# A change to a kernel

A Trainium2 kernel in raw Bass. Each change is traced through the code before it is run; then its result is given, and at the end why.

## The inputs

The reference program's inputs, by name, type and shape:

~~~text
x: float32 [32, 128, 128]
ctx_768: float32 [32, 128, 96]
mask_BxS_bk0: bool [32, 128]
L0_xattn_Wq: float32 [128, 128]
L0_xattn_Wkv: float32 [256, 96]
L0_ffn_router_w: float32 [128, 8]
L0_ffn_router_b: float32 [8]
L0_ffn_w1: float32 [8, 128, 256]
L0_ffn_b1: float32 [8, 256]
L0_ffn_w2: float32 [8, 256, 128]
L0_ffn_b2: float32 [8, 128]
L1_xattn_w_q: float32 [128, 1024]
L1_xattn_w_k: float32 [96, 1024]
L1_xattn_w_v: float32 [96, 1024]
L1_xattn_w_out: float32 [1024, 128]
L1_xattn_b_out: float32 [128]
L1_ffn_w_router: float32 [16, 128]
L1_ffn_gate_up_proj: float32 [16, 128, 512]
L1_ffn_down_proj: float32 [16, 256, 128]
L1_ffn_w_gate: float32 [256, 128]
L1_ffn_w_up: float32 [256, 128]
L1_ffn_w_down: float32 [128, 256]
~~~

## The kernel

This version passes the check below. Parts that the changes do not touch are left out, as marked.

~~~python
import numpy as np
import concourse.bass as bass
from concourse import mybir
from contextlib import ExitStack
F32 = mybir.dt.float32
BF16 = mybir.dt.bfloat16
I32 = mybir.dt.int32
U8 = mybir.dt.uint8
ALU = mybir.AluOpType
ACT = mybir.ActivationFunctionType
AX = mybir.AxisListType
NB = 32
P = 128
DM = 128
# ... lines 15 to 25 left out
LAST = NB - 1
# ... lines 27 to 101 left out
    for use in (("lg", NQD - 2), ("pv", LAST), ("rank", NQD - 2), ("rT", NQD - 1), ("lg", NQD - 1),
                ("rank", NQD - 1), "cells"):
# ... lines 104 to 106 left out
def need(eng, sem, value):
    if isinstance(value, int) and value <= 0:
        return
    eng.wait_ge(sem, value)
# ... lines 111 to 150 left out
LOAD_WARM, FIRST_WARM, SCATTER_WARM = 8, 3, 20
# ... lines 152 to 163 left out
SUMS_AT = (30, 36, 49, 55)
FIRST_NORMS = {38: 0, 43: 1}
WEIGHTS_AT = 12
KVS = (2, 3, 4, 5, 6, 7, 0, 1)
NKV = len(KVS)
NSPILL = NKV - 2
LIGHT = NKV - 1
SPILLS = NSPILL // 2
def reloaded(n):
    return SPILLS + (n - 2) // 2 + 1
def ctx_load(n):
    return 16 * ((n - NKV) // 2 + 1)
NT1, TILES1 = NB + E1, NB + E1 - 1
ROUND_UP = 1.5 * 2 ** 23 * P
PAIRED = 4 * LAST - 1
def output_bank(k):
    return 1 if k >= PAIRED and k % 2 else 0
ZROW = E0 * CAPS
RING = 8
NSLOT = 4
W1 = 2 * DM + 2
# ... lines 185 to 190 stand in the diff
ZR = 4
NFILLS = 3
# ... lines 193 to 198 stand in the diff
    ctx = ExitStack()
    with ctx:
        def sb(name, shape, dt=F32):
            return ctx.enter_context(nc.sbuf_tensor(name, shape, dt))
        def sem(name):
            return ctx.enter_context(nc.semaphore(name))
        rows = sb("rows", [P, NB, W1])
        x = rows[:, :, DM:2 * DM]
        qpadf = rows[:, :, 0:DM].rearrange("p (u j) n -> p u j n", j=QH)
        ident = sb("ident", [P, P])
        identb = sb("identb", [P, P], BF16)
        cmx1 = [sb(f"cmxb{p}", [P, P], BF16) for p in range(2)]
        cT1 = [sb(f"cTb{p}", [P, P], BF16) for p in range(2)]
        sel4 = sb("sel4", [P, QH, P], BF16)
        hm4 = sb("hm4", [P, QH])
        mask8 = sb("mask8", [P, NB], U8)
        mask = sb("mask", [P, NB])
        mhalf = sb("mhalf", [P, NB])
        st1, st2 = [sb(f"st{n}q", [P, 2, 6]) for n in (1, 2)]
        mv1, mv2 = [sb(f"mv{n}q", [P, NB, 2]) for n in (1, 2)]
        ve1, ve2, rp1, rs1, rs2, nb1, nb2 = [sb(n, [P, NB]) for n in ("vea", "veb", "rpa", "rsa", "rsb", "nba", "nbb")]
# ... lines 220 to 237 left out
        with ExitStack() as front_only:
            def fsb(name, shape, dt=F32):
                return front_only.enter_context(nc.sbuf_tensor(name, shape, dt))
# ... lines 241 to 257 left out
        pT = [sb(f"pT{h}", [P, 2, QH, P]) for h in range(2)]
# ... lines 259 to 263 left out
        hT = [sb(f"hT{p}", [P, 2, 2 * P]) for p in range(2)]
        sg = [sb(f"sg{p}", [P, 2, P]) for p in range(2)]
# ... lines 266 to 268 left out
        wgu = sb("wgu", [DM, 2 * F1])
        wdn = sb("wdn", [P, 2, DM])
# ... lines 271 to 297 left out
        selq = sb("selq", RQ, BF16)
        bestq = sb("bestq", [P, 2 * QH])
        slotf = sb("slotf", [P, 2, 2 * QH])
        sumq, selsum = sb("sumq", [P, E0], BF16), sb("selsum", [P, E0], BF16)
        padded, upto1 = sb("padded", [P, E1]), sb("upto1", [P, E1 + 1])
        base1, end1 = upto1[:, 0:E1], upto1[:, 1:E1 + 1]
        tile_past = pT[0][0:1, :, :, :].rearrange("p r c n -> p (r c n)")[:, 0:NT1 * E1]\
            .rearrange("p (t e) -> p t e", e=E1)
        tef = sb("tef", [1, NT1])
        tei = sb("tei", [1, NT1], I32)
        zero = sb("zero", [P, ZR, W1])
        lgf, oh1f = [t[:, :, :].rearrange("p b e -> p (b e)") for t in (lg, oh1)]
        past_buf = sb("past", [1, TABLE0 * NCK])
        left, upto, within_t = [lgf[:, n * NCELL:(n + 1) * NCELL] for n in range(3)]
        cell, cells_of = lgf[:, 3 * NCELL:3 * NCELL + 1], lgf[0:1, 4 * NCELL:4 * NCELL + TABLE0]
        chunk_of, tile_row = [oh1f[0:1, n * TABLE0:(n + 1) * TABLE0] for n in range(2)]
        needed, tile_no, eights = cellc[:, 0:NCELL], cellc[:, NCELL:NCELL + 1], cellc[0:1, NCELL + 1:NCELL + 1 + NCK]
        wk96, wv96 = [rows[0:DC, n * NCH:(n + 1) * NCH, 0:DM] for n in range(2)]
        xs = [rows[:, 2 * NCH + r, 0:DM] for r in range(X0)]
        ysb = [rows[:, 2 * NCH + X0 + r, 0:DM] for r in range(Y0)]
        xs1 = [rows[:, r, :] for r in range(XRING)]
        stage = [qT[r // 2][:, 4 * (r % 2):4 * (r % 2) + 4, :].rearrange("p c n -> p (c n)") for r in range(DEEP)]
# ... lines 320 to 325 stand in the diff
        gu = sb("gu", [DM, E1, 2 * F1])
        xna0 = gu[:, 0:NB * DM // (2 * F1), :].rearrange("p e f -> p (e f)").rearrange("p (b d) -> p b d", b=NB)
        w1r = gu[:, 8:13, :].rearrange("p e f -> p (e f)")[:, 0:E0 * W0].rearrange("p (e f) -> p e f", e=E0)
        dn = sb("dn", [P, E1, 2, DM])
        xnFT = dn[:, :, :, :].rearrange("p e c d -> p (e c) d")
        b2r = dn[:, 0:E0 // 2, :, :].rearrange("p e c d -> p (e c) d")
        w2r = dn[:, E0:2 * E0, :, :]
        qTqb = [dn[:, E0 // 2 + p, :, :].rearrange("p c d -> p (c d)").bitcast(BF16) for p in range(2)]
        buf0 = nc.dram_tensor("buf0", (ZROW, DM), F32, kind="Internal").ap()
        eo0 = nc.dram_tensor("eo0", (ZROW + P + TABLE0 * P, DM), F32, kind="Internal").ap()
        buf1 = nc.dram_tensor("buf1", (NT1 * P, W1), F32, kind="Internal").ap()
        kept = nc.dram_tensor("kept", (NSPILL, P, NCH * P), F32, kind="Internal").ap()
        keptv = nc.dram_tensor("keptv", (NSPILL, 2, P, NH * (D1 + 1)), BF16, kind="Internal").ap()
        out_rows = out.rearrange("p b d -> (p b) d")
        sf = ctx.enter_context(nc.psum_tensor("sf", [P, 4, 512], F32))
        mf = ctx.enter_context(nc.psum_tensor("mf", [P, 2, 512], F32))
        of = ctx.enter_context(nc.psum_tensor("of", [P, 512], F32))
        jf = ctx.enter_context(nc.psum_tensor("jf", [P, 512], F32))
        bank = [sf[:, n, :] for n in range(4)] + [mf[:, n, :] for n in range(2)] + [of[:, :]]
        cf0, cf = sf[:, 0, 0:P // 2].bitcast(BF16), mf[:, 0, 0:P // 2].bitcast(BF16)
        S1, M1p, J1 = sf[:, 0:2, :], mf, [sf[:, 2, :], sf[:, 3, :], jf[:, :]]
# ... lines 347 to 352 stand in the diff
        masked, scored = sem("masked"), sem("scored")
        x_in = [sem(f"x_in{n}") for n in range(QH)]
        x_rest = sem("x_rest")
        ctxq_in = [sem(f"ctxq_in{p}") for p in range(2)]
        st1_done, mv1_done, st2_done, mv2_done, root1, root2 = [sem(n) for n in (
            "st1_done", "mv1_done", "st2_done", "mv2_done", "root1", "root2")]
        xq_done, xn2_done = sem("xq_done"), sem("xn2_done")
        j_full, j_free, o_full, o_free = [sem(n) for n in ("j_full", "j_free", "o_full", "o_free")]
        sf_full, expf_done, mf_full, maxf_done, cf_full, cf_done = [sem(n) for n in (
            "sf_full", "expf_done", "mf_full", "maxf_done", "cf_full", "cf_done")]
        qpadf_done, qpadfb_done, qpad_clear = sem("qpadf_done"), sem("qpadfb_done"), sem("qpad_clear")
        qpadf_in, qpadfb_in = [[sem(f"{n}_in{p}") for p in range(2)] for n in ("qpadf", "qpadfb")]
        xf_done = sem("xf_done")
        vq_clear = sem("vq_clear")
        const_done = sem("const_done")
        zeroed = [sem(f"zeroed{n}") for n in range(2)]
        zero_loaded, cleared = sem("zero_loaded"), sem("cleared")
        rt = sem("rt")
        odds_done = sem("odds_done")
        sel_ready, rank_ready = sem("sel_ready"), sem("rank_ready")
        slots_ready = sem("slots_ready")
# ... lines 374 to 376 left out
        class Moe:
            def __init__(self, n):
# ... lines 379 to 395 left out
                self.sg_done = sem("sg_done")
                self.sh_done = sem("sh_done")
                self.sy_full = sem("sy_full")
                self.sy_done = sem("sy_done")
        M0, M1 = Moe(0), Moe(1)
# ... lines 401 to 425 left out
        with nc.Block(no_gpsimd_drain=True) as block:
            NLATER, NEXPERTS, NWEIGHTS, NPADS = 16 * 11, 16 * 2 * EPARTS, 16 * 6, 16 * QH
            @block.sync
            def _(sp):
# ... lines 430 to 458 left out
                def background(b):
# ... lines 460 to 462 left out
                    if b == EPARTS + 2:
                        load(((wgu, "wgu"), (wdn, "wdn")), M1.w_in)
# ... lines 465 to 591 left out
            def _(pool):
# ... lines 593 to 613 left out
                def rstd_first(n):
                    c, done = slice(n * QH, (n + 1) * QH), 2 + 5 * (n - 1)
                    pool.wait_ge(mv1_done, first_stats((n + 1) * QH - 1))
                    nc.gpsimd.tensor_scalar(ve1[:, c], mv1[:, c, 1], EPS, None, ALU.add).then_inc(root1, 1)
# ... lines 618 to 625 left out
                def rstd_second(n):
                    c = slice(n * QH, (n + 1) * QH)
                    pool.wait_ge(mv2_done, (n + 1) * QH)
                    nc.gpsimd.tensor_scalar(ve2[:, c], mv2[:, c, 1], EPS, None, ALU.add).then_inc(root2, 1)
# ... lines 630 to 711 left out
                def low_halves(b, h):
                    for n in range(2):
# ... lines 714 to 717 left out
                        nc.gpsimd.tensor_tensor(pl[h][:, :, c, :], pT[h][:, :, c, :], ph[h][:, :, c, :], ALU.subtract)\
                            .then_inc(L1.pl_done, 1)
                def attention():
# ... lines 721 to 728 left out
                    def bias(t):
                        pool.wait_ge(L1.xn_ready, t + 1)
                        nc.gpsimd.tensor_tensor(x[:, t, :], x[:, t, :], bo1[:, :], ALU.add).then_inc(L1.biased, 1)
# ... lines 732 to 785 left out
                for b in range(NB):
                    if b == 0 or b == NSLOT:
                        pool.wait_ge(slots_ready, NROUNDS + 1 + b // NSLOT)
                    pool.wait_ge(M1.sy_done, b + 1)
# ... lines 790 to 803 left out
            def _(pe):
                pe.wait_ge(const_done, 1)
                def warm(n, to=of):
                    for _ in range(n):
                        nc.tensor.matmul(to[:, :], ones[:, :], ones[:, :].unsqueeze(1).broadcast_to([P, QH, P]), start=True, stop=True)
                warm(NWARM, bank[3])
                def fill_front(what, n):
                    p = n % 2
                    if (what, n) == ("k", 0):
                        pe.wait_ge(k_loaded, 16)
                        pe.wait_ge(ctxq_in[0], 16)
                        nc.tensor.matmul(of[:, :], wk0[:, :], ctxq[0][:, :], start=True, stop=True).then_inc(o_full, 1)
# ... lines 816 to 821 left out
                    if what == "xT":
                        if n > 0:
                            pe.wait_ge(xq_done, (n + 1) * QH)
                        for u in range(QH):
                            if n == 0:
                                pe.wait_ge(xq_done, u + 1)
                            last = nc.tensor.transpose(jf[:, u * P:(u + 1) * P], xq[p][:, u, :], ident[:, :])
                    elif what == "q":
                        pe.wait_ge(j_free, J_USE["xT", n] + 1)
                        last = nc.tensor.matmul(jf[:, :], wq0[:, :], xqT[:, :], start=True, stop=True)
                    elif what == "k":
                        pe.wait_ge(ctxq_in[p], 16 * (n // 2 + 1))
                        last = nc.tensor.matmul(jf[:, :], wk0[:, :], ctxq[p][:, :], start=True, stop=True)
                    else:
                        pe.wait_ge(ctxq_in[p], 16 * (n // 2 + 1))
                        for u in range(QH):
                            last = nc.tensor.matmul(jf[:, u * P:(u + 1) * P], ctxq[p][:, u * P:(u + 1) * P], wv0[:, :],
# ... lines 839 to 883 left out
                def values(b):
# ... lines 885 to 888 left out
                    for j in range(QH):
                        for c in range(QH):
                            h = QH * c + j
                            last = nc.tensor.matmul(of[32 * c:32 * c + 32, j * P:(j + 1) * P], vq[q % 2][:, u, h, :],
                                                    pTf[p][:, h, :], start=True, stop=True)
                    last.then_inc(o_full, 1)
                def logits_front(n):
# ... lines 896 to 898 left out
                    for u in range(QH):
                        last = nc.tensor.matmul(of[:, u * E0:(u + 1) * E0], xrTq[:, u * P:(u + 1) * P], rw[0][:, :],
# ... lines 901 to 907 left out
                def rank_front(r):
# ... lines 909 to 912 left out
                    nc.tensor.matmul(of[:, 0:nb * E0], tri[:, :], flat, start=True, stop=False)
                    for j in range(1, nb):
                        nc.tensor.matmul(of[:, j * E0:nb * E0], ones[:, :], flat[:, 0:(nb - j) * E0], start=False, stop=False)
                    last = nc.tensor.matmul(of[:, 0:nb * E0], ones[:, :], selsum[:, :].unsqueeze(1).broadcast_to([P, nb, E0]),
                                            start=False, stop=True)
                    if r == NROUNDS - 1:
                        nc.tensor.matmul(of[:, nb * E0:(nb + 1) * E0], ones[:, :], selsum[:, :], start=True, stop=False)
                        for j in range(nb):
                            last = nc.tensor.matmul(of[:, nb * E0:(nb + 1) * E0], ones[:, :], flat[:, j * E0:(j + 1) * E0],
                                                    start=False, stop=(j == nb - 1))
                    last.then_inc(o_full, 1)
                def cells_across():
                    pe.wait_ge(cells_ready, 1)
                    pe.wait_ge(o_free, O_USE["cells"])
                    nc.tensor.matmul(of[0:1, 0:P], cell, ident[:, :], start=True, stop=True).then_inc(o_full, 1)
# ... lines 928 to 950 left out
                def output_across(n):
                    pe.wait_ge(o_free, O_USE["pv", n] + 1)
                    need(pe, j_free, J_USE["oT", n])
                    for j in range(QH):
                        last = nc.tensor.transpose(jf[:, j * P:(j + 1) * P], oE[n % 2][:, j * P:(j + 1) * P], ident[:, :])
                    last.then_inc(j_full, 1)
                def rows_across(n):
# ... lines 958 to 962 left out
                    ps, full = (jf, j_full) if rows_beside(n) else (of, o_full)
# ... lines 964 to 966 left out
                def front():
                    for b in STEPS:
                        due = front_quads(b)
                        if b == -3:
                            warm(GAP_WARM[0], bank[3])
                        if b == -2:
                            warm(GAP_WARM[1], bank[3])
                            coarse(0, 0)
                            warm(GAP_WARM[2], bank[3])
                            fill_front(*due["fill"])
                            coarse(0, 1)
                            warm(GAP_WARM[3], bank[3])
# ... lines 979 to 985 left out
                        if b == 0:
                            coarse(1, 1)
                            warm(STEP_WARM)
# ... lines 989 to 1150 left out
                def turn(b):
# ... lines 1152 to 1163 left out
                    if inside(b - 3):
                        last = nc.tensor.matmul(M1p[:, 1, 2 * P:2 * P + E1], xnFT[:, b - 3, :], rw[1][:, :],
                                                start=True, stop=True)
                    if ranked_at(b) is not None:
# ... lines 1168 to 1196 left out
                        fill("oT0", b - 1)
                        weigh(b - 1, 3)
                        score_half(b, 1)
                        coarse_half(b + 1, 1)
                        weigh(b, 0)
                        fill("oT1", b - 1)
                        if b < LIGHT:
                            fill("q0", b + 2)
                        else:
                            values_of(b + 1)
                        weigh(b, 1)
                        if b < LIGHT:
                            fill("y", b - 1)
                            turn(b)
                        else:
                            turn(b)
                            fill("y", b - 1)
                        if NKV <= b + 2 < NB:
                            keys(b + 2)
                def shared_gate(b):
                    if b == 0:
# ... lines 1218 to 1235 stand in the diff
                    c = 2 * P + (n - LAST + 2) * E1
                    pe.wait_ge(L1.moved_done, n + 4)
                    nc.tensor.matmul(M1p[:, 1, c:c + E1], xnFT[:, n, :], rw[1][:, :], start=True, stop=True)\
                        .then_inc(L1.moved_full, 1)
                def last_rows():
                    pe.wait_ge(L1.xnF_ready, NB)
                    nc.tensor.transpose(M1p[:, 1, P:2 * P], rows[:, LAST, 0:DM], ident[:, :]).then_inc(L1.moved_full, 1)
                def drain():
                    score_half(LAST, 0)
                    weigh(LAST - 1, 2)
                    weigh(LAST - 1, 3)
                    fill("oT0", LAST - 1)
                    score_half(LAST, 1)
                    fill("oT1", LAST - 1)
                    weigh(LAST, 0)
                    shared_gate(0)
                    weigh(LAST, 1)
                    fill("y", LAST - 1)
                    weigh(LAST, 2)
                    weigh(LAST, 3)
                    fill("oT0", LAST)
                    turn(LAST)
                    fill("oT1", LAST)
                    shared_gate(1)
                    fill("y", LAST)
                    turn(LAST + 1)
                    shared_down(0)
                    last_logits(LAST - 1)
                    shared_gate(2)
                    last_rows()
                    shared_down(1)
# ... lines 1267 to 1276 stand in the diff
                    for j in range(QH):
                        nc.tensor.matmul(jf[:, 0:E1], ones[:, :], selq1[:, j, :], start=(j == 0), stop=False)
                    nc.tensor.matmul(jf[:, 0:E1], ones[:, :], selsum1[:, :], start=False, stop=True).then_inc(rank_ready, 1)
                expert0 = [[pe.alloc_register(f"expert0{k}{u}") for u in range(4)] for k in range(3)]
                def body(t):
                    if t < NT0:
                        if t == 0:
                            pe.wait_ge(tiles_ready, 1)
                        if t % 4 == 0:
                            pe.load(expert0[t // 4 % 3], tiles0[0:1, 0, t:t + 4])
                        pe.wait_ge(M0.xs_in[t % X0], 16 * (t // X0 + 1))
                        need(pe, M0.xt_evac, t - 1)
                        nc.tensor.transpose(xt_bank[t % 2][:, 0:P], xs[t % X0], ident[:, :]).then_inc(M0.xt_full, 1)
                    if within(t - 2, NT0):
                        n = t - 2
                        if n == 0:
                            pe.wait_ge(M0.w_in, 48)
                            pe.wait_ge(L1.v_free, 2 * NKV - 2)
                        pe.wait_ge(M0.staged, n + 1)
                        pe.wait_ge(M0.xt_evac, n + 1)
                        need(pe, M0.h_done, n - 1)
                        for f in range(2):
                            last = nc.tensor.matmul(s_bank[n % 2][:, f * P:(f + 1) * P], stage0[n % DEEP][:, f * P:(f + 1) * P],
                                                    xsT0[n % DEEP], start=True, stop=True)
                        last.then_inc(M0.h_full, 1)
                    if within(t - 4, NT0):
# ... lines 1303 to 1309 left out
                        for f in range(2):
                            last = nc.tensor.matmul(st_bank[n % 2][:, 0:DM], hT1[n % DEEP][:, f, :],
# ... lines 1312 to 1330 left out
                values_ahead(2, 1)
                values_ahead(3, 0)
                values_ahead(3, 1)
                rank_front(NROUNDS - 1)
                keys_ahead(3, 0)
                keys_ahead(3, 1)
                for i in range(4, NKV):
                    for half in range(2):
                        values_ahead(i, half)
                    if i == 4:
                        cells_across()
                    for half in range(2):
                        keys_ahead(i, half)
                pe.wait_ge(o_free, O_USE["cells"] + 1)
                pe.wait_ge(M0.scattered, 16 * 2 * NB)
                warm(FIRST_WARM)
                for t in range(NT0 + 2):
                    body(t)
                turn(-2)
                body(NT0 + 2)
                fill("q0", 0)
                body(NT0 + 3)
# ... lines 1353 to 1361 stand in the diff
                pe.wait_ge(M1.sy_done, NB)
                for t in range(TILES1 + 4):
                    if t < TILES1:
                        if t % 4 == 0:
                            pe.load(expert[t // 4 % 3], tei[0:1, t:t + 4])
                        if t in (1, 2):
                            warm(TILE_WARM)
                        pe.wait_ge(M1.scaled, t + 1)
                        need(pe, M1.xt_evac, t - 1)
                        nc.tensor.transpose(pj_bank[t % 2][:, 0:P], xs1[t % XRING][:, 0:DM], ident[:, :]).then_inc(M1.xt_full, 1)
                    if within(t - 2, TILES1):
                        n = t - 2
                        pe.wait_ge(M1.staged, n + 1)
                        pe.wait_ge(M1.xt_evac, n + 1)
                        need(pe, M1.h_done, n - DEEP + 1)
                        for c in range(4):
                            last = nc.tensor.matmul(g_bank[n % DEEP][:, c * P:(c + 1) * P], stage[n % DEEP][:, c * P:(c + 1) * P],
                                                    xsT1[n % DEEP], start=True, stop=True)
                        last.then_inc(M1.h_full, 1)
                    if within(t - 4, TILES1):
                        n = t - 4
                        e = expert_of(n)
                        pe.wait_ge(M1.h_done, n + 1)
                        need(pe, M1.y_evac, n - 1)
                        for f in range(2):
                            last = nc.tensor.matmul(y_bank[n % 2], hT1[n % DEEP][:, f, :],
# ... lines 1388 to 1391 left out
            def _(act):
# ... lines 1393 to 1408 left out
                def fill_front(what, n):
                    p = n % 2
                    if (what, n) == ("k", 0):
                        act.wait_ge(o_full, O_USE["k", 0] + 1)
                        nc.scalar.copy(kTqb[0][:, :], of[:, :])
                        return
                    act.wait_ge(j_full, J_USE[what, n] + 1)
                    if what == "xT":
                        last = nc.scalar.copy(xqT[:, :], jf[:, :])
                    elif what == "q":
                        if n >= 1:
                            nc.scalar.copy(qTqb[p], jf[:, :])
                        else:
                            act.wait_ge(qpadfb_done, 2)
                        last = nc.scalar.copy(qTq[p][:, :], jf[:, :])
                    elif what == "k":
                        need(act, sf_full, 4 * QH * (n - 1))
                        need(act, mf_full, 2 * QH * (n - 1))
                        nc.scalar.copy(kTq[p][:, :], jf[:, :])
                        last = nc.scalar.copy(kTqb[p][:, :], jf[:, :])
                    else:
# ... lines 1430 to 1432 left out
                        last = nc.scalar.copy(vq[p][:, :, :, 0:D0].rearrange("p u h d -> p (u h) d"),
                                              jf[:, :].rearrange("p (g d) -> p g d", d=D0))
# ... lines 1435 to 1439 left out
                def take_logits(n):
                    act.wait_ge(o_full, O_USE["lg", n] + 1)
                    nc.scalar.copy(lg0[:, n * QH:(n + 1) * QH, :].rearrange("p u e -> p (u e)"),
                                   of[:, 0:QH * E0]).then_inc(o_free, 1)
                def take_output(n):
# ... lines 1445 to 1447 left out
                    nc.scalar.copy(oE[n % 2][:, :], of[:, :]).then_inc(o_free, 1)
                def take_rows(n):
                    if rows_beside(n):
                        act.wait_ge(j_full, J_USE["rT", n] + 1)
                        nc.scalar.copy(xrTq[:, :], jf[:, :]).then_inc(j_free, 1)
                    else:
                        act.wait_ge(o_full, O_USE["rT", n] + 1)
                        nc.scalar.copy(xrTq[:, :], of[:, :]).then_inc(o_free, 1)
                def front():
                    for b in STEPS:
# ... lines 1458 to 1476 left out
                        if b == -4:
                            nc.scalar.copy(kTq[0][:, :], of[:, :]).then_inc(o_free, 1)
# ... lines 1479 to 1529 left out
                def exponential(b, h):
# ... lines 1531 to 1533 left out
                    nc.scalar.activation(pT[h][:, :, :, :].rearrange("p r c n -> p r (c n)"), S1, ACT.Exp, scale=D1 ** -0.5)\
                        .then_inc(L1.exp_done, 1)
                def turn(b):
# ... lines 1537 to 1542 left out
                    if ranked_at(b) is not None:
# ... lines 1544 to 1550 left out
                    else:
                        if ns:
                            last = nc.scalar.copy(xrn[ns[0] % 2][:, :], M1p[:, 1, 0:P])
                        if inside(b - 2):
                            last = nc.scalar.copy(xnFT[:, b - 2, :], M1p[:, 1, P:2 * P])
# ... lines 1556 to 1570 left out
                        if b < LIGHT:
                            high_half(b, 0)
                        if b + 1 < NKV:
                            make_coarse(b + 1, 1)
                        take("q1", b + 1)
                        if b >= LIGHT and inside(b + 2):
                            take("q0", b + 2)
                        take("oT0", b - 1)
                        exponential(b, 1)
                        take("oT1", b - 1)
                        if b < LIGHT:
                            take("q0", b + 2)
                        else:
                            take_values(b + 1)
                        turn(b)
                        if b + 2 < NKV:
                            make_coarse(b + 2, 0)
                        if NKV <= b + 2 < NB:
                            take_keys(b + 2)
                def high_half(b, h):
                    act.wait_ge(L1.exp_done, 2 * b + h + 1)
                    act.wait_ge(L1.pv_full, 4 * (b - 1) + 2 * h + 2)
# ... lines 1593 to 1600 stand in the diff
                    exponential(LAST, 1)
                    take("oT1", LAST - 1)
                    nc.scalar.activation(table[:, :], mhalf[:, 0:1], ACT.Silu)
                    shared_gate(0)
                    take("oT0", LAST)
                    turn(LAST)
                    take("oT1", LAST)
                    shared_gate(1)
                    turn(LAST + 1)
                    act.wait_ge(L1.moved_full, MOVED1[LAST + 1] + 2)
                    nc.scalar.copy(lg[:, LAST - 1, :], M1p[:, 1, 2 * P + E1:2 * P + 2 * E1]).then_inc(L1.lg_done, 1)
                    shared_gate(2)
                    act.wait_ge(L1.moved_full, MOVED1[LAST + 1] + 3)
                    nc.scalar.copy(xnFT[:, LAST, :], M1p[:, 1, P:2 * P]).then_inc(L1.moved_done, 1)
                    for b in range(3, NB):
                        shared_gate(b)
                def body(t):
                    if t < NT0:
                        act.wait_ge(M0.xt_full, t + 1)
                        need(act, M0.h_full, t - DEEP + 1)
                        nc.scalar.copy(xsT0[t % DEEP], xt_bank[t % 2][:, 0:P]).then_inc(M0.xt_evac, 1)
                    if within(t - 2, NT0):
                        n = t - 2
                        act.wait_ge(M0.h_full, n + 1)
                        need(act, M0.y_full, n - DEEP + 1)
                        for f in range(2):
                            last = nc.scalar.activation(hT1[n % DEEP][:, f, :], s_bank[n % 2][:, f * P:(f + 1) * P],
                                                        ACT.Gelu, bias=stage0[n % DEEP][:, F0 + f:F0 + f + 1])
# ... lines 1629 to 1656 left out
                def stage_weights(t):
# ... lines 1658 to 1660 left out
                    need(act, M1.h_full, t - DEEP + 1)
                    nc.scalar.copy(stage[t % DEEP], gu[:, bass.ds(e, 1), :].squeeze(1)).then_inc(M1.staged, 1)
                stage_weights(0)
                stage_weights(1)
                for t in range(TILES1 + 2):
                    if t < TILES1:
                        act.wait_ge(M1.xt_full, t + 1)
                        need(act, M1.h_full, t - DEEP + 1)
                        nc.scalar.copy(xsT1[t % DEEP], pj_bank[t % 2][:, 0:P]).then_inc(M1.xt_evac, 1)
                    if within(t - 2, TILES1):
                        n = t - 2
                        act.wait_ge(M1.h_full, n + 1)
                        need(act, M1.h_done, n - DEEP + 1)
                        nc.scalar.activation(sg1[n % DEEP], g_bank[n % DEEP][:, 0:2 * P].rearrange("p (c n) -> p c n", c=2),
                                             ACT.Silu).then_inc(M1.h_act, 1)
# ... lines 1676 to 1678 left out
            def _(dve):
# ... lines 1680 to 1715 left out
                def begin_first(r):
# ... lines 1717 to 1721 left out
                    link(nc.vector.tensor_tensor(lgq[:, 0:nb, :], lg0[:, c, :],
                                                 rb0[:, :].unsqueeze(1).broadcast_to([P, nb, E0]), ALU.add))
# ... lines 1724 to 1727 left out
                def begin_second(r):
                    bs = round_batches(r)
                    nb, c, fl = len(bs), slice(bs[0], bs[-1] + 1), "p b e -> p (b e)"
                    link(nc.vector.scalar_tensor_tensor(lhq[:, 0:nb, :].rearrange(fl), ohq[:, 0, 0:nb, :].rearrange(fl), -1e30,
                                                        lgq[:, 0:nb, :].rearrange(fl), ALU.mult, ALU.add))
                    largest(lhq[:, 0:nb, :], v2[:, c], nb)
                def end_second(r):
                    nb = len(round_batches(r))
                    first_of(ohq[:, 1, 0:nb, :], nb)
                    nc.vector.tensor_tensor(selq[:, 0:nb, :], ohq[:, 0, 0:nb, :], ohq[:, 1, 0:nb, :], ALU.add)\
# ... lines 1738 to 1747 left out
                def take_ranks(r):
                    nb, tt = len(round_batches(r)), nc.vector.tensor_tensor
                    rp = of[:, 0:nb * E0].rearrange("p (b e) -> p b e", e=E0)
                    dve.wait_ge(o_full, O_USE["rank", r] + 1)
                    if r == NROUNDS - 1:
                        counts = of[:, nb * E0:(nb + 1) * E0].unsqueeze(1).broadcast_to([P, NCK, E0])
                        grid = "p (j e) -> p j e"
                        link(nc.vector.scalar_tensor_tensor(left.rearrange(grid, e=E0), counts, float(P - 1),
                                                            needed.rearrange(grid, e=E0), ALU.add, ALU.is_ge))
                    link(tt(keepq[:, 0:nb, :], rp, base0[:, 0:E0].unsqueeze(1).broadcast_to([P, nb, E0]), ALU.add))
                    nc.vector.scalar_tensor_tensor(rkq[:, 0:nb, :], rp, float(CAP), keepq[:, 0:nb, :], ALU.is_lt, ALU.mult)\
                        .then_inc(o_free, 1)
                def make_slots(r):
# ... lines 1761 to 1766 left out
                    nc.vector.tensor_scalar(slots0[:, :, c], slotf[:, :, 0:nb], float(ZROW), None, ALU.add)\
                        .then_inc(slots_ready, 1)
                def number_cells():
                    dve.wait_ge(const_done, 16)
                    link(nc.vector.tensor_tensor_scan(upto, unit[:, :], left, 0.0, ALU.mult, ALU.add))
                    link(nc.vector.tensor_scalar(within_t, upto, tile_no, None, ALU.is_le))
                    nc.vector.reduce_sum(cell, within_t, AX.X).then_inc(cells_ready, 1)
                def list_tiles():
# ... lines 1775 to 1777 left out
                    nc.vector.tensor_copy(cells_of, of[0:1, 0:TABLE0]).then_inc(o_free, 1)
# ... lines 1779 to 1782 left out
                    stt(tiles0[0:1, 0, :], chunk_of, -float(E0), cells_of, ALU.mult, ALU.add).then_inc(tiles_ready, 1)
                    link(ts(chunk_of, chunk_of, float(P - E0 * CAPS), None, ALU.mult))
                    link(stt(tile_row, cells_of, float(CAPS), chunk_of, ALU.mult, ALU.add))
                    ts(tiles0[0:1, 1, :], tile_row, 0.0, None, ALU.add).then_inc(tiles_ready, 1)
                    link(ts(chunk_of, tiota[:, :], float(P), float(ZROW + P - CAP), ALU.mult, ALU.add))
                    link(nc.vector.tensor_tensor(chunk_of, chunk_of, past[:, :, NCK - 1], ALU.mult))
                    link(nc.vector.tensor_tensor(tile_row, tile_row, chunk_of, ALU.add))
                    ts(tiles0[0:1, 2, :], tile_row, 0.0, None, ALU.add).then_inc(tiles_ready, 1)
                def count_chosen(r):
                    nb, tt = len(round_batches(r)), nc.vector.tensor_tensor
                    if r < NROUNDS - 1:
                        with nc.allow_low_precision("whole numbers up to 32"):
                            link(nc.vector.reduce_sum(sumq[:, :], selq[:, 0:nb, :].rearrange("p b e -> p e b"), AX.X))
                        link(tt(selsum[:, :], selsum[:, :], sumq[:, :], ALU.add))
                oj = jf[:, :].rearrange("p (j c r) -> p j c r", j=QH, c=QH)
# ... lines 1798 to 1805 left out
                def add_front(n):
                    dve.wait_ge(j_free, J_USE["oT", n] + 1)
                    nc.vector.tensor_tensor(x[:, n, :], x[:, n, :], o0[:, :], ALU.add).then_inc(xf_done, 1)
# ... lines 1809 to 1829 left out
                def spread_coarse(b):
# ... lines 1831 to 1833 left out
                    nc.vector.tensor_tensor(qpadfb[:, b, :, :], jf[:, b * P:(b + 1) * P].unsqueeze(1).broadcast_to([P, QH, P]),
                                            hm4[:, :].unsqueeze(2).broadcast_to([P, QH, P]), ALU.mult).then_inc(qpadfb_done, 1)
                def front():
                    nc.vector.memset(qpadfb[:, QH:2 * QH, :, :], 0.0).then_inc(qpad_clear, 1)
                    nc.vector.memset(qpadf[:, QH:2 * QH, :, :], 0.0).then_inc(qpad_clear, 1)
                    for t in (0, 2):
                        stats_of(t, t + 2)
                        dve.wait_ge(mv1_done, first_stats(t + 1))
                        nc.vector.tensor_scalar(ve1[:, t:t + 2], mv1[:, t:t + 2, 1], EPS, None, ALU.add).then_inc(mv1_done, 1)
# ... lines 1843 to 1911 left out
                def high_half(b, h):
# ... lines 1913 to 1915 left out
                    nc.vector.tensor_copy(ph[h][:, :, :, :], pT[h][:, :, :, :]).then_inc(L1.ph_done[h], 1)
# ... lines 1917 to 1937 left out
                def combine_with(t, k):
                    dve.wait_ge(e_in[t % 4][k], 16 * (t // 4 + 1))
                    need(dve, e_used, 2 * t + k)
                    nc.vector.scalar_tensor_tensor(x[:, t, :], gb[t % 4 * 2 + k][:, :], wt[k][:, t:t + 1],
                                                   x[:, t, :], ALU.mult, ALU.add).then_inc(e_used, 1)
# ... lines 1943 to 1948 left out
                def aggregate_before(t):
                    link(nc.vector.bn_aggr(mvA[:, t, :], stA[t % 2][:, :]))
                    nc.vector.tensor_scalar(veA[:, t:t + 1], mvA[:, t, 1:2], EPS, None, ALU.add).then_inc(L1.veA_done, 1)
# ... lines 1952 to 1960 left out
                def aggregate_after(n):
                    link(nc.vector.bn_aggr(mvF[:, n, :], stF[n % 2][:, :]))
                    nc.vector.tensor_scalar(veF[:, n:n + 1], mvF[:, n, 1:2], EPS, None, ALU.add).then_inc(L1.veF_done, 1)
# ... lines 1964 to 1977 left out
                def keep_ranks(q):
# ... lines 1979 to 1984 left out
                    link(tt(selsum1[:, :], selsum1[:, :], sumq1[:, :], ALU.add))
                def add_output(n):
                    L1.full(dve, "y", n)
                    dve.wait_ge(L1.biased, n + 1)
                    nc.vector.tensor_tensor(x[:, n, :], x[:, n, :], J1[L1.bank_of("y", n)][:, 0:DM], ALU.add)\
                        .then_inc(L1.pj_free[L1.bank_of("y", n)], 1)
                def attention():
# ... lines 1992 to 2006 left out
                    for b in range(1, LIGHT):
# ... lines 2008 to 2022 left out
                        if ranked_at(b - 1) is not None:
# ... lines 2024 to 2027 left out
                    for b in range(LIGHT, LAST):
                        half_max(b + 1, 0)
                        evacuate(b - 1, 2)
                        high_half(b, 0)
                        if inside(b + 4):
                            stats_before(b + 4)
                            aggregate_before(b + 4)
                        evacuate(b - 1, 3)
                        half_max(b + 1, 1)
                        evacuate(b, 0)
                        high_half(b, 1)
                        normal_after(b - 2)
                        low_values(b + 1)
                        evacuate(b, 1)
                        add_output(b - 1)
                        stats_after(b - 1)
                        aggregate_after(b - 1)
                        if b % QH == 3 and 0 <= (b - 7) // QH:
                            choose_expert((b - 7) // QH)
                        if ranked_at(b - 1) is not None:
                            keep_ranks(ranked_at(b - 1))
                        if inside(b + 5):
                            combine(b + 5)
                        if inside(b + 4):
# ... lines 2052 to 2064 stand in the diff
                    if part == 0:
                        dve.wait_ge(L1.lg_done, LAST)
                        link(nc.vector.reduce_max(v1[:, c], lg[:, c, :], AX.X))
                        link(tt(w, lg[:, c, :], v1[:, c].unsqueeze(2).broadcast_to([P, QH - 1, E1]), ALU.is_equal))
                        link(tt(w, w, rv, ALU.mult))
                    else:
                        link(nc.vector.reduce_max(bestq[:, 0:QH - 1], w, AX.X))
                        link(tt(oh1[:, c, :], rv, bestq[:, 0:QH - 1].unsqueeze(2).broadcast_to([P, QH - 1, E1]), ALU.is_equal))
                        link(nc.vector.tensor_scalar(selq1[:, 0:QH - 1, :], oh1[:, c, :], 1.0, None, ALU.mult))
                def choose_last():
                    ts, best, top = nc.vector.tensor_scalar, bestq[:, QH - 1:QH], v1[:, LAST:NB]
                    logits = M1p[:, 1, 2 * P + 2 * E1:2 * P + 3 * E1]
                    dve.wait_ge(L1.moved_full, MOVED1[LAST + 1] + 4)
                    link(nc.vector.reduce_max(top, logits, AX.X))
                    link(nc.vector.scalar_tensor_tensor(wk[:, QH - 1, :], logits, top, rev[:, :], ALU.is_equal, ALU.mult))
                    link(nc.vector.reduce_max(best, wk[:, QH - 1, :], AX.X))
                    ts(selq1[:, QH - 1, :], rev[:, :], best, None, ALU.is_equal).then_inc(sel_ready, 1)
                    link(ts(oh1[:, LAST, :], rev[:, :], best, None, ALU.is_equal))
                def scores_of(c):
                    link(nc.vector.tensor_scalar(v2[:, c], v2[:, c], 1.0, None, ALU.add))
                    link(nc.vector.reciprocal(rows[:, c, SCORE], v2[:, c]))
                def drain():
# ... lines 2087 to 2095 left out
                    evacuate(LAST, 2)
                    evacuate(LAST, 3)
                    product(0)
                    stats_after(LAST - 1)
                    aggregate_after(LAST - 1)
                    keep_ranks(NQD - 2)
                    normal_after(LAST - 1)
                    product(1)
                    link(nc.vector.memset(upto1[:, 0:1], 0.0))
                    dve.wait_ge(scored, NQD - 1)
                    scores_of(slice(0, NB - QH))
                    add_output(LAST)
                    stats_after(LAST)
                    aggregate_after(LAST)
                    choose_three(0)
                    normal_after(LAST)
                    add_shared(0)
                    choose_three(1)
                    choose_last()
                    product(2)
                    expert_slots()
                    for b in range(4, NB):
# ... lines 2118 to 2125 stand in the diff
                    link(tt(wk[:, 0:n, :], oh1[:, c, :], base1.unsqueeze(1).broadcast_to([P, n, E1]), ALU.mult))
                    link(nc.vector.reduce_sum(v4[:, c], wk[:, 0:n, :], AX.X))
                    tt(slot[2][:, c], v4[:, c], v3[:, c], ALU.add).then_inc(slots_ready, 1)
                def expert_slots():
                    tt, ts = nc.vector.tensor_tensor, nc.vector.tensor_scalar
                    c = slice(NB - QH, NB)
                    dve.wait_ge(rank_ready, 1)
                    link(ts(padded[:, :], jf[:, 0:E1], P / 2 - 0.5, ROUND_UP, ALU.add, ALU.add))
                    link(ts(padded[:, :], padded[:, :], ROUND_UP, None, ALU.subtract))
                    link(nc.vector.tensor_tensor_scan(end1, unit[:, 0:E1], padded[:, :], 0.0, ALU.mult, ALU.add))
                    slots_of(range(NSLOT))
                    product(3)
                    add_shared(1)
                    link(tt(wk[:, 0:QH, :], of[:, 0:QH * E1].rearrange("p (b e) -> p b e", e=E1), oh1[:, c, :], ALU.mult))
                    link(nc.vector.reduce_sum(v3[:, c], wk[:, 0:QH, :], AX.X))
                    add_shared(2)
                    dve.wait_ge(scored, NQD)
                    scores_of(c)
                    slots_of(range(NSLOT, NB))
                def tile_experts(step):
                    ts = slice(step % 2 * (NT1 // 2), (step % 2 + 1) * (NT1 // 2))
                    if step < 2:
# ... lines 2148 to 2155 left out
                def first_weights(step):
                    if step == 0:
                        dve.wait_ge(odds_done, 2)
                        link(ts(v3[:, :], v4[:, :], 1.0, None, ALU.add))
# ... lines 2160 to 2170 left out
                def stage_first(t):
# ... lines 2172 to 2178 left out
                    need(dve, M0.h_done, t - DEEP + 1)
                    nc.vector.tensor_copy(stage0[t % DEEP], w1r[:, bass.ds(e, 1), :].squeeze(1)).then_inc(M0.staged, 1)
                def body(t):
                    if t + 2 < NT0:
                        stage_first(t + 2)
                    if within(t - 4, NT0):
# ... lines 2185 to 2188 left out
                        tt(ysb[n % Y0], st_bank[n % 2][:, 0:DM], b2r[:, bass.ds(e, 1), :].squeeze(1), ALU.add)\
# ... lines 2190 to 2240 left out
                for t in range(TILES1 + 4):
                    if t + 1 < TILES1:
                        scale(t + 1)
                    if within(t - 2, TILES1):
                        n = t - 2
                        dve.wait_ge(M1.h_act, n + 1)
                        need(dve, M1.y_full, n - DEEP + 1)
                        nc.vector.tensor_tensor(hT1[n % DEEP], sg1[n % DEEP],
                                                g_bank[n % DEEP][:, 2 * P:4 * P].rearrange("p (c n) -> p c n", c=2),
                                                ALU.mult).then_inc(M1.h_done, 1)
                    if within(t - 4, TILES1):
# ... lines 2252 to 2255 left out
                        nc.vector.tensor_tensor(ysb1[n % YRING], y_bank[n % 2], xs1[n % XRING][:, DM:2 * DM], ALU.add)\
                            .then_inc(M1.y_evac, 1)
def kernel(x, ctx_768, mask_BxS_bk0, L0_xattn_Wq, L0_xattn_Wkv, L0_ffn_router_w, L0_ffn_router_b, L0_ffn_w1,
# ... lines 2259 to 2273 left out
    arrays = {
# ... lines 2275 to 2304 left out
        "wgu": lay(np.concatenate([np.asarray(L1_ffn_w_gate).T, np.asarray(L1_ffn_w_up).T], 1)),
        "wdn": lay(np.asarray(L1_ffn_w_down).T.reshape(2, P, DM).transpose(1, 0, 2)),
# ... lines 2307 to 2319 left out
~~~

## The check

Each version is built for the chip and then run in the instruction-level simulator with its race detector on. The run must end, and the outputs must be finite and agree with the reference within bounds. A version can fail by a data race, a semaphore race, a deadlock, NaN or inf, wrong values, a read of memory that it has not written, or a refusal by the build. The simulator fills memory that was never written with NaN and refuses most reads of bytes that still belong to an earlier tile.

## Change 1, to the kernel above

~~~diff
--- before.py
+++ after.py
@@ -185,6 +185,7 @@
 SCORE, ID = 2 * DM, 2 * DM + 1
 XRING, YRING, XSEMS = 20, 8, 6
 DEEP = 4
+BEHIND = 3
 XPARTS = 4
 XB = NB // XPARTS
 EPARTS = 4
@@ -193,6 +194,10 @@
 X0, Y0 = 6, 6
 LAG0 = X0 + 4
 DRAIN0 = 4
+def shared_slot(b):
+    return b % 4 if b >= 4 else b % 2
+def shared_before(b):
+    return b - 4 if b >= 8 else 2 if b >= 6 else b - 2
 def within(t, n):
     return not isinstance(t, int) or 0 <= t < n
 def build(nc, a, out):
@@ -320,6 +325,7 @@
         sg1 = [kT[r // 2][:, 2 * (r % 2):2 * (r % 2) + 2, :] for r in range(DEEP)]
         xsT1 = [xsT[r // 2][:, r % 2, :] for r in range(DEEP)]
         hT1 = [hT[r // 2][:, :, (r % 2) * P:(r % 2 + 1) * P] for r in range(DEEP)]
+        sgs = [t[:, :, :] for t in sg] + [pT[1][:, r, 0:2, :] for r in range(2)]
         ysb1 = [rows[:, XRING + r, 0:DM] for r in range(YRING)]
         W0 = F0 + 2
         stage0, xsT0 = [s[:, 0:W0] for s in stage], [s[:, 3 * P:4 * P] for s in stage]
@@ -347,6 +353,8 @@
         s_bank, st_bank, pj_bank, xt_bank = bank[0:2], bank[2:4], bank[4:6], (of, jf)
         o_bank = [of[:, 0:QH * (D1 + 1)], mf[:, 0, 0:QH * (D1 + 1)]]
         g_bank, y_bank = bank[0:4], (of[:, 0:DM], jf[:, 0:DM])
+        gs_bank = s_bank + pj_bank
+        sy_bank = [t[:, 0:DM] for t in (st_bank[1], st_bank[0], of, jf)]
         k_loaded, ident_loaded, mask_loaded, q_loaded = [sem(n) for n in ("k_loaded", "ident_loaded", "mask_loaded", "q_loaded")]
         later_loaded, experts_loaded, weights_loaded = sem("later_loaded"), sem("experts_loaded"), sem("weights_loaded")
         selector_set, coarse_kept = sem("selector_set"), sem("coarse_kept")
@@ -1218,18 +1226,18 @@
                         pe.wait_ge(M1.w_in, 32)
                         pe.wait_ge(L1.exp_done, 2 * NB)
                     pe.wait_ge(L1.moved_done, MOVED1[b + 2] + 1)
-                    need(pe, M1.sh_done, b - 1)
+                    need(pe, M1.sh_done, shared_before(b) + 1)
                     for c in range(4):
-                        last = nc.tensor.matmul(s_bank[b % 2][:, c * P:(c + 1) * P], wgu[:, c * P:(c + 1) * P], xnFT[:, b, :],
+                        last = nc.tensor.matmul(gs_bank[shared_slot(b)][:, c * P:(c + 1) * P], wgu[:, c * P:(c + 1) * P], xnFT[:, b, :],
                                                 start=True, stop=True)
                     last.then_inc(M1.g_full, 1)
                 def shared_down(b):
                     if b < 2:
                         pe.wait_ge(L1.pj_free[1 - b], BANK_USES[1 - b])
                     pe.wait_ge(M1.sh_done, b + 1)
-                    need(pe, M1.sy_done, b - 1)
+                    need(pe, M1.sy_done, shared_before(b) + 1)
                     for c in range(2):
-                        last = nc.tensor.matmul(st_bank[1 - b % 2][:, 0:DM], hT[b % 2][:, c, 0:P], wdn[:, c, :], start=(c == 0),
+                        last = nc.tensor.matmul(sy_bank[shared_slot(b)], hT1[b % DEEP][:, c, :], wdn[:, c, :], start=(c == 0),
                                                 stop=(c == 1))
                     last.then_inc(M1.sy_full, 1)
                 def last_logits(n):
@@ -1267,10 +1275,13 @@
                     last_logits(LAST)
                     shared_gate(3)
                     last_ranks()
-                    for b in range(4, NB + 2):
+                    shared_gate(4)
+                    shared_down(2)
+                    shared_gate(5)
+                    for b in range(6, NB + BEHIND):
                         if inside(b):
                             shared_gate(b)
-                        shared_down(b - 2)
+                        shared_down(b - BEHIND)
                 def last_ranks():
                     pe.wait_ge(sel_ready, NROUNDS + NQD)
                     rank_rows(of[:, 0:QH * E1])
@@ -1353,9 +1364,9 @@
                 attention()
                 drain()
                 pe.wait_ge(slots_ready, NROUNDS + 3)
-                warm(SCATTER_WARM)
+                warm(SCATTER_WARM, bank[0])
                 pe.wait_ge(M1.scattered, 16 * NB)
-                warm(LOAD_WARM)
+                warm(LOAD_WARM, bank[0])
                 expert = [[pe.alloc_register(f"expert{k}{u}") for u in range(4)] for k in range(3)]
                 def expert_of(t):
                     return pe.snap(expert[t // 4 % 3][t % 4], min_val=0, max_val=E1 - 1)
@@ -1593,8 +1604,9 @@
                     nc.scalar.copy(ph[h][:, :, :, :], pT[h][:, :, :, :]).then_inc(L1.ph_done[h], 1)
                 def shared_gate(b):
                     act.wait_ge(M1.g_full, b + 1)
-                    need(act, M1.sh_done, b - 1)
-                    nc.scalar.activation(sg[b % 2][:, :, :], s_bank[b % 2][:, 0:2 * P], ACT.Silu).then_inc(M1.sg_done, 1)
+                    need(act, M1.sh_done, b - DEEP + 1)
+                    nc.scalar.activation(sgs[b % DEEP], gs_bank[shared_slot(b)][:, 0:2 * P].rearrange("p (c n) -> p c n", c=2),
+                                         ACT.Silu).then_inc(M1.sg_done, 1)
                 def drain():
                     exponential(LAST, 0)
                     take("oT0", LAST - 1)
@@ -2052,13 +2064,13 @@
                             normal_before(b + 4)
                 def product(b):
                     dve.wait_ge(M1.sg_done, b + 1)
-                    need(dve, M1.sy_full, b - 1)
-                    nc.vector.tensor_tensor(hT[b % 2][:, :, 0:P], sg[b % 2][:, :, :],
-                                            s_bank[b % 2][:, 2 * P:4 * P].rearrange("p (c n) -> p c n", c=2),
+                    need(dve, M1.sy_full, b - DEEP + 1)
+                    nc.vector.tensor_tensor(hT1[b % DEEP], sgs[b % DEEP],
+                                            gs_bank[shared_slot(b)][:, 2 * P:4 * P].rearrange("p (c n) -> p c n", c=2),
                                             ALU.mult).then_inc(M1.sh_done, 1)
                 def add_shared(b):
                     dve.wait_ge(M1.sy_full, b + 1)
-                    nc.vector.tensor_tensor(x[:, b, :], x[:, b, :], st_bank[1 - b % 2][:, 0:DM], ALU.add).then_inc(M1.sy_done, 1)
+                    nc.vector.tensor_tensor(x[:, b, :], x[:, b, :], sy_bank[shared_slot(b)], ALU.add).then_inc(M1.sy_done, 1)
                 def choose_three(part):
                     tt, c, w = nc.vector.tensor_tensor, slice(NB - QH, LAST), wk[:, 0:QH - 1, :]
                     rv = rev[:, :].unsqueeze(1).broadcast_to([P, QH - 1, E1])
@@ -2118,8 +2130,10 @@
                         if NB // 2 <= b <= NB // 2 + 4:
                             tile_experts(b - NB // 2)
                         product(b)
-                        add_shared(b - 1)
-                    add_shared(LAST)
+                        if b >= 2 * BEHIND:
+                            add_shared(b - BEHIND)
+                    for b in range(NB - BEHIND, NB):
+                        add_shared(b)
                 def slots_of(bs):
                     tt, n = nc.vector.tensor_tensor, len(bs)
                     c = slice(bs[0], bs[-1] + 1)
~~~

### Trace

1. Hunks in order.
- `BEHIND = 3` is a lag constant.
- `shared_slot` and `shared_before` map a batch to a slot and to the batch whose use must be over.
- `sgs`: four SiLU buffers, `sg[0]`, `sg[1]` and two pieces of `pT[1]`.
- `gs_bank` is bank[0], bank[1], bank[4], bank[5]. `sy_bank` is the first 128 columns of bank[3], bank[2], `of`, `jf`.
- PE `shared_gate`/`shared_down`: new banks, `hT1` as stationary, new thresholds on `sh_done` and `sy_done`.
- PE drain: down runs three behind gate.
- The two warm calls before the tile loop move from `of` to `bank[0]`.
- ACT `shared_gate`: output in `sgs[b % 4]`, threshold b - 3.
- DVE `product`/`add_shared`: new buffers, `sy_full` threshold b - 3.
- DVE loop: add runs three behind product.

2. Slots. b = 0..3 give 0, 1, 0, 1; b = 4..7 give 0, 1, 2, 3; b = 8 gives 0. Previous users: 2→0, 3→1, 4→2, 5→3, 8→4, 9→5, 10→6, 31→27. `shared_before` returns exactly these. For b = 6 and 7 it returns 2, although slots 2 and 3 have no earlier shared user, so older users need their own check. For b = 0 and 1 the threshold is -1 or 0, and `need` returns at once.

3. Does gate(6) overwrite live data in bank[4] = `mf[:, 0]`? Its late printed use is `o_bank[1]`, read by `evacuate(LAST, ...)` on DVE. Those calls stand before `product(0)`. Gate(6) waits for `sh_done >= 3`, which is `product(2)`. VectorE is a strict FIFO, so the evacuations are over. The coarse maxima there were read earlier still in the DVE stream.

4. Does gate(7) overwrite live data in bank[5] = `mf[:, 1]`? It holds logits for LAST-1, the transposed last rows and logits for LAST. ACT copies the first, then the rows with `moved_done`. PE `last_logits(LAST)` waits for `moved_done` at `n + 4` before gate(7), so both ACT reads are over. The third is read by `choose_last` through `reduce_max(top, logits)` and the next instruction, both linked and both before `product(2)`. The wait `sh_done >= 3` covers them. This is what the constant 2 is for.
The `start=True` of gate(7) clears the bits of the whole bank, but no accumulation is open there: every transpose and logits matmul is a complete group.

5. Can down(6) clobber the ranks in `of`, or down(7) the counts in `jf`? `last_ranks` fills both. DVE reads `jf[:, 0:E1]` before `product(3)`, and reads `of[:, 0:QH * E1]` between `add_shared(1)` and `add_shared(2)`. Down(6) and down(7) wait for `sy_done >= 3`, the increment of `add_shared(2)`. Both reads precede it. The wait is exact for `of`, with no slack.
Down(0) and down(1) keep bank[3] and bank[2], with the same `pj_free[1 - b]` waits, since `sy_bank[b]` equals the old `st_bank[1 - b]`.

6. Is `pT[1]` free when ACT writes `sgs[2]`? ACT writes it for b = 2 after `g_full >= 3`. PE issues gate(2) after `weigh(LAST, 3)`. The readers of `pT[1]` are the high-half copy (`ph_done`) and Pool's `low_halves` subtraction (`pl_done`). The wait lines inside `weigh` are left out. The matmuls there use the high and low halves made from `pT[1]`, and each of its printed readers produces one of them. PE completion of gate(2) therefore follows those products in the printed structure.
`exponential(LAST, 1)` is earlier on ACT itself, and PE waited for it with `exp_done` at `2 * NB` in `shared_gate(0)`, so ACT's wait for `g_full >= 3` covers it. `tile_past` lives in `pT[0]` only, so `tile_experts` at b = 16..20 does not meet it. No printed line reads `pT[1]` later.

7. Recycling of `sgs` and `hT1`. ACT gate(b) waits for `sh_done >= b - 3`, so product(b-4) has read the same `sgs`. Product(4) waits for `sy_full >= 1`, so down(0) has read `hT1[0]`; product(31) waits for 28, down(27). The reader and writer agree on `b % DEEP`. `hT1[2]` is `hT[1][:, :, 0:P]`, disjoint from `hT1[1] = hT[0][:, :, P:2P]`. Layer 0 used the same slots before attention.
All shapes are [P, 2, P] in the product, with one PSUM input, and [P, P] for each stationary slice. Every matmul output stays within one bank.

8. Does PE issue every batch once? Downs 0, 1, 2 are explicit. The loop b = 6..34 issues downs 3..31. Gates 0..5 are explicit, and 6..31 come in the loop while `inside(b)` holds. DVE adds 0, 1, 2 explicitly, 3..28 at b = 6..31, then 29, 30, 31. Products 0..3 are explicit and 4..31 follow. The counts match, and the order of each increment is ascending.

9. Deadlock at the start? `last_ranks` needs `sel_ready`, given in `choose_last` before `product(2)`. Gate(4) needs product 2, and down(2) needs product 2 and add 0. Gate(5) needs product 3, which sits after `rank_ready` and needs gate(3): both are already issued. DVE `add_shared(2)` needs down(2), issued before gate(5). Then gate(6), and down(3) needs product 3 and add 1. Gate(7), and down(4) needs product 4 and add 2. Down(5), after gate(8), needs add 3. DVE does that after product(6), which needs gate(6) and `sy_full >= 3`. All are available.

10. Middle and end. At PE b = 16: gate(16) needs product 12; down(13) needs product 13 and add 9. DVE product(16) needs ACT gate(16) and down(12), issued at b = 15; its add(13) needs down(13), issued right after gate(16). At the end, down(31) needs product 31 and add 27, which DVE does at b = 30. No cycle forms.

11. Warm calls. Do they race on `bank[0]`? Its last user is b = 28, read by ACT and product(28). PE has already waited for `sh_done >= 32` in down(31), which also follows ACT's reads through `sg_done`. So `bank[0]` is free, while `of` would still hold down(30) for `add_shared(30)`; the move fits. `warm(TILE_WARM)` still uses `of`, but comes after `pe.wait_ge(M1.sy_done, NB)`, and the first y matmul into `of` is at t = 4.

12. Hand-over to the tile loop. Transposes into bank[4] and bank[5], and gates into bank[0..3], follow that same `sy_done` wait, so the last adds are finished. DVE writes `hT1[0..3]` after `add_shared(31)` waited for `sy_full >= 32`, so downs 28..31 have read them. Closed.

13. No new SBUF or PSUM tensor is allocated. The riskiest new accesses are down(6) into `of`, closed by `need(pe, M1.sy_done, shared_before(b) + 1)` = 3, and gate(7) into bank[5], closed by `sh_done >= 3`. The remaining risk is in left-out lines: an unseen alias of `pT[1]` or the waits of `weigh`. The forecast is a pass.

Verdict before the run: it passes the check (chance of passing: 88 in 100).

### Result

The version passed the check. It also gave the right result on a Trainium2 chip.

## Why change 1 passed

A near version failed with a data race:

~~~text
PsumBankConflict: PSUM bank conflict (core 0): PE WRITE(sf) and the earlier DVE READ(sf) both use PSUM bank 2, partitions 0-31, and nothing orders them: the earlier instruction is DVE instruction #1518 and engine PE is only synchronized with DVE instructions through #1517.
Prior Instruction I-24483 : DVE TensorTensor wait:S[sy_full]>=2 out=[dt.float32@rows_set+386:[[8256, 128], [1, 128]]] in=[dt.float32@rows_set+386:[[8256, 128], [1, 128]], dt.float32@sf_set+1024:[[2048, 128], [1, 128]]] op=AluOpType.add  update:S[sy_done]++1
[cut]
~~~

From that version to this one (the hunks that bear on the fault; 3 others are left out):

~~~diff
--- before.py
+++ after.py
@@ -186,5 +186,5 @@
 XRING, YRING, XSEMS = 20, 8, 6
 DEEP = 4
-SY, BEHIND = 8, 3
+BEHIND = 3
 XPARTS = 4
 XB = NB // XPARTS
@@ -195,8 +195,8 @@
 LAG0 = X0 + 4
 DRAIN0 = 4
-def gate_slot(b):
+def shared_slot(b):
     return b % 4 if b >= 4 else b % 2
-def gate_before(b):
-    return b - 4 if b >= 8 else b - 2 if b < 6 else None
+def shared_before(b):
+    return b - 4 if b >= 8 else 2 if b >= 6 else b - 2
 def within(t, n):
     return not isinstance(t, int) or 0 <= t < n
@@ -355,5 +355,5 @@
         g_bank, y_bank = bank[0:4], (of[:, 0:DM], jf[:, 0:DM])
         gs_bank = s_bank + pj_bank
-        sy_bank = [st_bank[1 - r % 2][:, r // 2 * P:(r // 2 + 1) * P] for r in range(SY)]
+        sy_bank = [t[:, 0:DM] for t in (st_bank[1], st_bank[0], of, jf)]
         k_loaded, ident_loaded, mask_loaded, q_loaded = [sem(n) for n in ("k_loaded", "ident_loaded", "mask_loaded", "q_loaded")]
         later_loaded, experts_loaded, weights_loaded = sem("later_loaded"), sem("experts_loaded"), sem("weights_loaded")
@@ -1237,7 +1236,7 @@
                         pe.wait_ge(L1.pj_free[1 - b], BANK_USES[1 - b])
                     pe.wait_ge(M1.sh_done, b + 1)
-                    need(pe, M1.sy_done, b - SY + 1)
+                    need(pe, M1.sy_done, shared_before(b) + 1)
                     for c in range(2):
-                        last = nc.tensor.matmul(sy_bank[b % SY], hT1[b % DEEP][:, c, :], wdn[:, c, :], start=(c == 0),
+                        last = nc.tensor.matmul(sy_bank[shared_slot(b)], hT1[b % DEEP][:, c, :], wdn[:, c, :], start=(c == 0),
                                                 stop=(c == 1))
                     last.then_inc(M1.sy_full, 1)
@@ -2068,9 +2067,9 @@
                     need(dve, M1.sy_full, b - DEEP + 1)
                     nc.vector.tensor_tensor(hT1[b % DEEP], sgs[b % DEEP],
-                                            gs_bank[gate_slot(b)][:, 2 * P:4 * P].rearrange("p (c n) -> p c n", c=2),
+                                            gs_bank[shared_slot(b)][:, 2 * P:4 * P].rearrange("p (c n) -> p c n", c=2),
                                             ALU.mult).then_inc(M1.sh_done, 1)
                 def add_shared(b):
                     dve.wait_ge(M1.sy_full, b + 1)
-                    nc.vector.tensor_tensor(x[:, b, :], x[:, b, :], sy_bank[b % SY], ALU.add).then_inc(M1.sy_done, 1)
+                    nc.vector.tensor_tensor(x[:, b, :], x[:, b, :], sy_bank[shared_slot(b)], ALU.add).then_inc(M1.sy_done, 1)
                 def choose_three(part):
                     tt, c, w = nc.vector.tensor_tensor, slice(NB - QH, LAST), wk[:, 0:QH - 1, :]
~~~

The place that could most easily have broken is `shared_down(3)`, which writes bank 2 while `add_shared(1)` may still read it. The skill's PSUM page decides it: two engines must be kept apart by bank × quadrant, not by address.

In the near version `sy_bank` cut banks 3 and 2 into eight column slots. Batch 1 had columns 0 to 127 of bank 2 and batch 3 had columns 128 to 255. Its wait, `b - SY + 1`, was -4 for batch 3, so `need` issued nothing. `shared_down(3)` still waited for `sh_done` >= 4, the increment of `product(3)`. On DVE `add_shared(1)` comes directly after `product(3)`. The message fits: the earlier read waits for `sy_full` >= 2, takes `sf_set+1024` (bank 2, column 0), and is #1518, while PE is synchronized through #1517. That #1517 is `product(3)` and the write is `shared_down(3)` is likely; the message names neither.

Here each live output has a bank of its own, and `need(pe, M1.sy_done, shared_before(b) + 1)` gives `sy_done` >= 2 for batch 3, the increment of `add_shared(1)`. Batch 4 waits for 3, batch 8 for 5, batch 31 for 28: in each of these the previous user of that bank.

The trace in hindsight. Steps 2 and 9 decided it: the slot table and "down(3) needs product 3 and add 1".
Step 4 is false in "This is what the constant 2 is for": `shared_down(2)` already waited for `sh_done` >= 3 before gate(6), and `shared_down(3)` for 4 before gate(7).
Step 5 is false in "The wait is exact for `of`, with no slack": `shared_down(5)` already waited for `sy_done` >= 4, and `shared_down(6)` itself waits for `sh_done` >= 7, both past the rank read. Step 13 names those same redundant waits as the closing lines.
Step 6 rested on left-out waits inside `weigh`, and step 3 on the unprinted body of `evacuate`; the simulator pass settles both for its checks, and the chip gave the right result.

To carry over. When PSUM outputs between TensorE and VectorE get new slots and a longer lag, check that each matmul waits for the last read of any part of its bank, not only of its own columns.
